# A change to a kernel

A Trainium2 kernel in raw Bass. Each change is traced through the code before it is run; then its result is given, and at the end why.

## The kernel

This version passes the check below. Parts that the changes do not touch are left out, as marked.

~~~python
from contextlib import ExitStack
import concourse.bass as bass
from concourse import mybir
F32 = mybir.dt.float32
BF16 = mybir.dt.bfloat16
I32 = mybir.dt.int32
ALU = mybir.AluOpType
ACT = mybir.ActivationFunctionType
AX = mybir.AxisListType
N = 3125
NP = 125
T = N // NP
D = 256
# ... lines 14 to 33 left out
    def sb(self, n, shape, dtype=F32):
        return self.stack.enter_context(self.nc.sbuf_tensor(f"{self.name}_{n}", shape, dtype))
    def ps(self, n, shape, dtype=F32):
        return self.stack.enter_context(self.nc.psum_tensor(f"{self.name}_{n}", shape, dtype))
    def sem(self, n):
        handle = self.stack.enter_context(self.nc.semaphore(f"{self.name}_{n}"))
        self.mine.append(handle.num)
        return handle
    def own_sem(self, n):
        return self.nc.alloc_semaphore(f"{self.name}_{n}")
def constants(nc, const):
    with Scope(nc, "constants") as k:
        counted, across = k.sb("counted", [128, 256], I32), k.sb("across", [128, 1], I32)
        set_up, cut = k.sem("set_up"), k.sem("cut")
# ... lines 48 to 59 left out
            def _(dve):
                dve.wait_ge(cut, 4)
                dve.tensor_copy(const["ramp"][:, :], counted[:, :])
                dve.tensor_copy(const["up"][:, :], across[:, :])
                dve.memset(const["zeros"][:, :], 0.0)
SLOTS = 8
# ... lines 66 to 68 left out
        return nc.dram_tensor(f"{name}_{n}", shape, F32, kind="Internal").ap()
# ... lines 70 to 73 left out
def sort_edges(nc, edge, src, dst, attr, E, const, name, inv_deg=None):
# ... lines 75 to 77 left out
    BLOCKS = (J + 127) // 128
    with Scope(nc, name) as k:
        sb, sem = k.sb, k.sem
        load = sb("load", [128, J, 4])
# ... lines 82 to 90 left out
            at = j.sb("at", [128, J, 2]) if attr is not None else None
            work, slot, spare_f = j.sb("work", [128, J]), j.sb("slot", [128, J]), j.sb("spare_f", [128, J])
            whole, mask, spare = j.sb("whole", [128, J], I32), j.sb("mask", [128, J], I32), j.sb("spare", [128, J], I32)
# ... lines 94 to 96 left out
            cleared, loaded, made, step = j.sem("cleared"), j.sem("loaded"), j.sem("made"), j.sem("step")
# ... lines 98 to 122 left out
                def _(pool):
                    pool.iota(spare[:, :], pattern=[[1, J]], base=room, channel_multiplier=J).then_inc(made, 1)
                    pool.memset(pad[:, :, :], 0.0)
                    pool.drain()
                    pool.memset(pad[:, :, 0].bitcast(I32), N)
                    pool.memset(pad[:, :, 1], -1e6).then_inc(padded, 1)
                @block.tensor
                def _(pe):
                    for n, of in enumerate((key, tile_f)):
                        pe.wait_ge(keyed, 1)
                        for b in range(BLOCKS):
                            c = min(128, J - b * 128)
                            ins = pe.transpose(turn_ps[0:c, n, b, :], of[:, b * 128:b * 128 + c], const["eye"][:, :])
                        ins.then_inc(across, 1)
                @block.scalar
                def _(act):
                    for n in range(2):
                        act.wait_ge(across, n + 1)
                        tail = J - (BLOCKS - 1) * 128
                        act.copy(turned[:, n, 0:BLOCKS - 1, :], turn_ps[:, n, 0:BLOCKS - 1, :])
                        act.copy(turned[0:tail, n, BLOCKS - 1, :], turn_ps[0:tail, n, BLOCKS - 1, :]).then_inc(moved, 1)
# ... lines 144 to 183 left out
            dve.tensor_tensor(hot_l[:, n, :, :], const["ramp"][:, 0:NP].unsqueeze(1).to_broadcast([128, STREAMS, NP]), loc[:, at].unsqueeze(2).to_broadcast([128, STREAMS, NP]), ALU.is_equal)
            return dve.tensor_tensor(hot_t[:, n, :, :], const["ramp"][:, 0:T].unsqueeze(1).to_broadcast([128, STREAMS, T]), tile_f[:, at].unsqueeze(2).to_broadcast([128, STREAMS, T]), ALU.is_equal)
# ... lines 186 to 192 left out
            total, need, need_i, incl = j.sb("total", [T, 128]), j.sb("need", [T, 128]), j.sb("need_i", [T, 128], I32), j.sb("incl", [T, 128])
# ... lines 194 to 249 left out
                def _(act):
                    if inv_deg is not None:
                        act.wait_ge(rooting, 1)
                        act.activation(inv_deg[0:NP, :], inv_deg[0:NP, :], ACT.Sqrt).then_inc(rooted, 1)
# ... lines 254 to 257 left out
            same, picked = j.sb("same", [128, STREAMS, 128]), j.sb("picked", [128, STREAMS, 128])
# ... lines 259 to 261 left out
            scattered = j.own_sem("scattered")
# ... lines 263 to 265 left out
                def _(sp):
                    for i in range(GROUPS):
                        if i >= 3:
                            sp.wait_ge(ranked, i - 2)
                        at = slice(i * STREAMS, (i + 1) * STREAMS)
                        sp.dma_start(tile_row[:, i % 3, :], along(edge["tiles"][at, :].rearrange("c e -> (c e)"), T)).then_inc(came[i % 3], 16)
                        sp.dma_start(key_row[:, i % 3, :, :].rearrange("p c e -> p (c e)"), along(edge["keys"][at, :].rearrange("c e -> (c e)"), 128)).then_inc(came[i % 3], 16)
                @block.scalar
                def _(act):
                    for i in range(GROUPS):
                        act.wait_ge(updated, i + 1)
                        if i >= 2:
                            act.wait_ge(looked, i - 1)
                        act.copy(table[:, i % 2, :, :], S_ps[0:T, :, :]).then_inc(copied, 1)
# ... lines 280 to 313 left out
                        dve.tensor_scalar(hot_tT[:, n, :], tile_row[:, i % 3, :], const["up"][0:T, :], None, ALU.is_equal).then_inc(hot_ready, 1)
                        for u in range(STREAMS):
                            c = i * STREAMS + u
                            ins = dve.scalar_tensor_tensor(out=same[:, u, :], in0=key_row[:, i % 3, u, :], scalar=key[:, c:c + 1], in1=const["before"][:, :], op0=ALU.is_equal, op1=ALU.mult, accum_out=rank[:, n, u:u + 1])
# ... lines 318 to 337 left out
        at_i, at = j.sb("at_i", [128, G], I32), j.sb("at", [128, G])
        past, tile_f = j.sb("past", [128, G, T]), j.sb("tile_f", [128, G])
# ... lines 340 to 343 left out
        back, counted, ready, across, flat_ready, wrote, around, masks, lasts, done = (j.sem(n) for n in (
            "back", "counted", "ready", "across", "flat_ready", "wrote", "around", "masks", "lasts", "done"))
# ... lines 346 to 367 left out
            def _(pool):
                pool.iota(at_i[:, :], pattern=[[NP, G]], base=0, channel_multiplier=0).then_inc(counted, 1)
            @block.tensor
            def _(pe):
                pe.wait_ge(ready, 1)
                pe.transpose(t_ps[0:G, 0:NP], node[0:NP, :], const["eye"][0:NP, 0:NP]).then_inc(across, 1)
                pe.wait_ge(lasts, 1)
                pe.transpose(l_ps[0:NP, 0:G], lastT[0:G, :], const["eye"][0:G, 0:G]).then_inc(across, 1)
# ... lines 376 to 406 left out
                dve.tensor_copy(edge["last"][0:NP, :], l_ps[0:NP, 0:G])
FLOOR = -1e20
BLOCK = 4
def edge_pass(nc, edge, table, kind, H, dv, row_width, per_target, scores, acc, const, name, ring, more=(), lent=None, tops=False):
# ... lines 411 to 415 left out
    BLOCKS = (G + BLOCK - 1) // BLOCK
    RING = ring + len(more)
    HOTS, PARTS = 11, 7
    floor = 0.0 if kind == "dot" else FLOOR
    size = [min(BLOCK, G - b * BLOCK) for b in range(BLOCKS)]
    with Scope(nc, name) as k:
        sb, ps, sem = k.sb, k.ps, k.sem
        own_rows = sb("rows", [128, ring, SLOTS, row_width])
        rows = [own_rows[:, n, :, :] for n in range(ring)] + list(more)
# ... lines 425 to 437 left out
        upto, whole = sb("upto", [8, 2, BLOCK * NP]), sb("whole", [8, BLOCK * NP])
# ... lines 439 to 444 left out
        total_ps = ps("total_ps", [128, 2, 512])
# ... lines 446 to 474 left out
            def _(sp):
                for b in range(BLOCKS):
                    n, m = b % 2, size[b] * NP
                    if b >= 2:
                        sp.wait_ge(scanned, b - 1)
                    for to, of in ((fresh, "fresh"), (ending, "ending")):
                        sp.dma_start(to[0:H, n, 0:m], along(edge[of][b * BLOCK:b * BLOCK + size[b], :].rearrange("g p -> (g p)"), H)).then_inc(masks[n], 16)
# ... lines 482 to 583 left out
                    dve.tensor_scalar(hot[0:NP, g % HOTS, :], const["ramp"][0:NP, 0:2 * NP], edge["rel"][0:NP, g:g + 1], None, ALU.is_equal).then_inc(hot_ready, 1)
# ... lines 585 to 645 left out
                    dve.tensor_scalar(d_hot[0:H, :], const["ramp"][0:H, 0:NP], edge["d0"][0:H, b * BLOCK:b * BLOCK + 1], None, ALU.is_equal)
                    dve.drain()
                    dve.tensor_scalar(spread[0:H, 0:H], const["eye"][0:H, 0:H], rise[0:H, :], -1.0, ALU.mult, ALU.mult).then_inc(spread_ready, 1)
# ... lines 649 to 692 left out
def sum_pass(nc, edge, table, width, acc, const, name):
    G, data, ids = edge["G"], edge["data"], edge["tile_of"]
    RING, HOTS, PARTS = 4, 6, 3
    with Scope(nc, name) as k:
        rows = k.sb("rows", [128, RING, SLOTS, width])
        hot, part = k.sb("hot", [128, HOTS, 2 * NP]), k.sb("part", [128, PARTS, width])
        part_ps = [k.ps(f"part_ps{n}", [128, 512]) for n in range(2)]
        total_ps = [k.ps(f"total_ps{n}", [128, 2, 512]) for n in range(2)]
# ... lines 701 to 734 left out
            def _(act):
                for g in range(G):
                    act.wait_ge(slot_summed, (g + 1) * SLOTS)
                    if g >= PARTS:
                        act.wait_ge(totalled, g - PARTS + 1)
                    act.copy(part[0:NP, g % PARTS, :], part_ps[g % 2][0:NP, 0:width]).then_inc(part_kept, 1)
# ... lines 741 to 745 left out
                    dve.tensor_scalar(hot[0:NP, g % HOTS, :], const["ramp"][0:NP, 0:2 * NP], edge["rel"][0:NP, g:g + 1], None, ALU.is_equal).then_inc(hot_ready, 1)
# ... lines 747 to 759 left out
def flat(ap):
    return ap.rearrange("p a b -> p (a b)")
def along(row, parts):
    return row.unsqueeze(0).to_broadcast([parts] + list(row.shape))
def on_vector(nc, name, steps, loads=(), stores=(), roots=()):
    with Scope(nc, name) as k:
        asked, given = k.sem("asked"), k.sem("given")
        turn = [0]
# ... lines 768 to 771 left out
        loaded, done, stored = k.sem("loaded"), k.sem("done"), k.sem("stored")
# ... lines 773 to 792 left out
            def _(act):
                for n, at in enumerate(roots):
                    act.wait_ge(asked, n + 1)
                    act.activation(at, at, ACT.Sqrt).then_inc(given, 1)
def tile_norm(nc, x, out, name, width=D, gain=None, shift=None, eps=1e-5, groups=1, add_to=None, tiles=T, square=None):
# ... lines 798 to 800 left out
    with Scope(nc, name) as k:
# ... lines 802 to 808 left out
        cut = [lambda a: a[0:NP, :, :].rearrange("p t (g w) -> p (t g) w", g=G)][0]
        wide = [NP, tiles * G, width]
        m, v = flat(mean[0:NP, :, :]), flat(var[0:NP, :, :])
        def steps(dve, root):
# ... lines 813 to 828 left out
            if gain is not None:
                if gain.shape[-1] == width and G > 1:
                    rows = [r[0:NP, :].unsqueeze(1).to_broadcast(wide) for r in (g_row, b_row)]
                    view = cut(out)
                else:
                    rows = [r[0:NP, :].unsqueeze(1).to_broadcast([NP, tiles, G * width]) for r in (g_row, b_row)]
# ... lines 835 to 841 left out
        on_vector(nc, name, steps, loads, roots=[v])
def row_norm(nc, x, out, name, gain, shift, eps, add_to):
    with Scope(nc, name) as k:
        stats, both = k.sb("stats", [128, T, 6]), k.sb("both", [128, T, 2])
        rstd, offset = k.sb("rstd", [128, T]), k.sb("offset", [128, T])
        loaded, asked, given, ready, applied = (k.sem(n) for n in ("loaded", "asked", "given", "ready", "applied"))
# ... lines 848 to 851 left out
            def _(sp):
                if gain is not None:
                    sp.dma_start(g_row[0:NP, :], along(gain, NP)).then_inc(loaded, 16)
                    sp.dma_start(b_row[0:NP, :], along(shift, NP)).then_inc(loaded, 16)
            @block.scalar
            def _(act):
                act.wait_ge(asked, 1)
                act.activation(rstd[0:NP, :], rstd[0:NP, :], ACT.Sqrt).then_inc(given, 1)
                act.wait_ge(ready, 1)
                for t in range(1, T, 2):
                    act.activation(out[0:NP, t, :], x[0:NP, t, :], ACT.Identity, bias=offset[0:NP, t:t + 1], scale=rstd[0:NP, t:t + 1]).then_inc(applied, 1)
# ... lines 863 to 888 left out
def turn_rows(nc, rows, turned, const, name, halves=2):
# ... lines 890 to 895 left out
            def _(pe):
                for n, (h, c) in enumerate(jobs):
                    if n >= 4:
                        pe.wait_ge(copied[n % 2], (n - 4) // 2 + 1)
                    for j, t in enumerate(TILES[c]):
                        ins = pe.transpose(bank[n % 4][:, j, 0:NP], rows[0:NP, t, h * 128:(h + 1) * 128], const["eye"][0:NP, 0:NP])
                    ins.then_inc(made, 1)
# ... lines 903 to 910 left out
            def _(act):
                copies(act, 0, act.copy)
            @block.vector
            def _(dve):
                copies(dve, 1, dve.tensor_copy)
def project(nc, parts, weights, cols, put, name, bias=None, loads=(), last=None, weights_sb=None, bias_sb=None):
    with Scope(nc, name) as k:
# ... lines 918 to 924 left out
        loaded, made, used = k.sem("loaded"), k.sem("made"), k.sem("used")
# ... lines 926 to 932 left out
            def _(sp):
                for to, of in todo:
                    sp.dma_start(to, of).then_inc(loaded, 16)
# ... lines 936 to 955 left out
def put_rows(to, add=None):
    def put(dve, t, bank, bias):
        at = to[0:NP, t, 0:bank.shape[-1]]
# ... lines 959 to 968 left out
def perceptron(nc, parts, layers, E, func, y, name, gates=None, affine=None):
    KIN = len(parts)
    dims = [KIN * 128] + [l[0].shape[-1] for l in layers]
    hidden = len(layers) - 1
    SLOTS = 1 if E == 1 else 2
    blocks = [max(1, d // 128) for d in dims]
    size = [min(128, d) for d in dims]
    BANKS = 4
    MADE = 7 * sum(blocks[1:-1])
    with Scope(nc, name) as k:
# ... lines 979 to 987 left out
        h_bank = [k.ps(f"h_bank{n}", [128, 512]) for n in range(BANKS)]
        y_bank = [k.ps(f"y_bank{n}", [128, 512]) for n in range(2)]
        loaded = [k.sem(f"loaded{s}") for s in range(SLOTS)]
        h_made, h_ready, y_made, y_free, y_added, own_ready = (k.sem(n) for n in ("h_made", "h_ready", "y_made", "y_free", "y_added", "own_ready"))
# ... lines 992 to 996 left out
        order = []
# ... lines 998 to 1000 left out
        def loop(eng, body, start=0):
# ... lines 1002 to 1006 left out
        with nc.Block() as block:
            @block.sync
            def _(sp):
                def load(i, s):
# ... lines 1011 to 1030 left out
            def _(pe):
                def make_hidden(i, f, l):
                    s, c = flow[f]
                    n0, n = CHUNKS[c]
                    for m in range(blocks[l]):
                        at = nth_hidden(f, l, m)
                        need = at + 1
                        if l > 1:
                            need = max(need, BANKS + nth_hidden(f, l - 1, blocks[l - 1] - 1) + 1)
# ... lines 1040 to 1072 left out
            def _(act):
                act.sem_inc(h_ready, BANKS)
                def body(i):
                    for at, (f, l, m) in enumerate(order):
                        s, c = flow[f]
                        n = CHUNKS[c][1]
                        act.wait_ge(h_made, i * MADE * BODY + at + 1)
                        act.activation(h[l - 1][f % 2][:, m, 0:n], h_bank[at % BANKS][0:size[l], 0:n], func, bias=b[s][l - 1][:, m:m + 1]).then_inc(h_ready, 1)
                loop(act, body)
            @block.vector
            def _(dve):
# ... lines 1084 to 1090 left out
                def body(i):
                    if affine is not None:
                        dve.wait_ge(loaded[0], 16 * NL * (i + 1))
                        own_input(i, 0)
                        own_input(i, 1)
                    for f, (s, c) in enumerate(flow):
                        if c == 0:
                            dve.wait_ge(loaded[s], 16 * NL * (i + 1))
                        for t in TILES[c]:
                            n = s * T + t
                            dve.wait_ge(y_made, i * BODY * T + n + 1)
                            dve.tensor_tensor(biased[0:NP, n % 2, :], y_bank[n % 2][0:NP, 0:D], b_last[s][0:NP, :], ALU.add).then_inc(y_free, 1)
# ... lines 1103 to 1110 left out
                        if affine is not None and f + 2 < len(flow):
                            if flow[f + 2][1] == 0:
                                dve.wait_ge(loaded[flow[f + 2][0]], 16 * NL * (i + 1))
                            own_input(i, f + 2)
                loop(dve, body)
def gram(nc, left, right, out, name, m_cols=D, n_cols=D, extra=None):
    blocks = m_cols // 128
    with Scope(nc, name) as k:
        bank = [k.ps(f"bank{m}", [128, 512]) for m in range(blocks)]
        made = k.sem("made")
        with nc.Block() as block:
            @block.tensor
            def _(pe):
                for m in range(blocks):
                    for t in range(T):
                        ins = pe.matmul(bank[m][:, 0:n_cols], left[0:NP, t, m * 128:(m + 1) * 128], right[0:NP, t, 0:n_cols], start=(t == 0), stop=(t == T - 1 and extra is None))
                    if extra is not None:
                        ins = pe.matmul(bank[m][:, 0:n_cols], extra[0], extra[1], start=False, stop=True)
                    ins.then_inc(made, 1)
            @block.vector
            def _(dve):
                for m in range(blocks):
                    dve.wait_ge(made, m + 1)
                    dve.tensor_copy(out[:, m, 0:n_cols], bank[m][:, 0:n_cols])
def product(nc, left, right, out, name, bank_parts=128, scale=None):
    blocks = max(1, left[0].shape[-1] // 128)
    cols = right[0].shape[-1]
    rows = min(128, left[0].shape[-1])
    with Scope(nc, name) as k:
        bank = [k.ps(f"bank{m}", [128, 512]) for m in range(blocks)]
        made = k.sem("made")
        with nc.Block() as block:
            @block.tensor
            def _(pe):
                for m in range(blocks):
                    for q in range(len(left)):
                        ins = pe.matmul(bank[m][0:rows, 0:cols], left[q][:, m * 128:m * 128 + rows], right[q], start=(q == 0), stop=(q == len(left) - 1))
                    ins.then_inc(made, 1)
            @block.vector
            def _(dve):
                for m in range(blocks):
                    dve.wait_ge(made, m + 1)
                    if scale is None:
                        dve.tensor_copy(out[0:rows, m, 0:cols], bank[m][0:rows, 0:cols])
                    else:
                        dve.tensor_scalar(out[0:rows, m, 0:cols], bank[m][0:rows, 0:cols], scale, None, ALU.mult)
def keep_blocks(nc, mats, size, name, fill=0.0):
    with Scope(nc, name) as k:
        cut, cut2 = k.sem("cut"), k.sem("cut2")
        with nc.Block() as block:
            @block.gpsimd
            def _(pool):
                n = 0
                for row0, mat, cols in mats:
                    for b in range(0, cols, size):
                        v = mat[:, b:b + size]
                        pool.affine_select(out=v, in_=v, compare_op=ALU.is_ge, fill=fill, base=row0 - b, pattern=[[0, size]], channel_multiplier=1).then_inc(cut, 1)
                        n += 1
                        pool.wait_ge(cut, n)
                        pool.affine_select(out=v, in_=v, compare_op=ALU.is_ge, fill=fill, base=b + size - 1 - row0, pattern=[[0, size]], channel_multiplier=-1).then_inc(cut, 1)
# ... lines 1171 to 1191 left out
        def _(act):
            steps(act)
# ... lines 1194 to 1196 left out
        def _(dve):
            for to, value in pairs:
                dve.memset(to, value)
def finish_heads(nc, acc, H, dv, out, name, eps=0.0, eps_rows=None, loads=()):
# ... lines 1201 to 1214 left out
def join_self(nc, acc, values, own, H, dv, slope, name):
    W = H * (dv + 1)
    with Scope(nc, name) as k:
# ... lines 1218 to 1235 left out
        def join(dve):
# ... lines 1237 to 1247 left out
def add_rows(nc, to, of, name, also=None):
# ... lines 1249 to 1256 left out
def softmax_of(nc, s, E, name, keep=None, normal=True):
    with Scope(nc, name) as k:
        top = k.sb("top", [128, T])
        wide = [NP, T, E]
        def before(dve):
# ... lines 1262 to 1272 left out
def normalise(dve, s, total, E):
    dve.reduce_sum(total[0:NP, :], s[0:NP, :, :], axis=AX.X)
    dve.drain()
    dve.reciprocal(total[0:NP, :], total[0:NP, :])
    dve.drain()
    dve.tensor_tensor(s[0:NP, :, :], s[0:NP, :, :], total[0:NP, :].unsqueeze(2).to_broadcast([NP, T, E]), ALU.mult)
def choose_two(nc, s, keep, lower, E, name):
    with Scope(nc, name) as k:
        gt, eq, rank = k.sb("gt", [128, T, E, E]), k.sb("eq", [128, T, E, E]), k.sb("rank", [128, T, E])
        on_vector(nc, name, lambda dve: top_two(dve, s, gt, eq, rank, keep, lower, E))
def node_norm(nc, x, square, gain, shift, const, name):
    with Scope(nc, name) as k:
# ... lines 1285 to 1287 left out
        loaded, squared, summed = k.sem("loaded"), k.sem("squared"), k.sem("summed")
        asked, given = k.sem("asked"), k.sem("given")
        wide = [NP, T, D]
        with nc.Block() as block:
            @block.sync
            def _(sp):
                sp.dma_start(g_row[0:NP, :], along(gain, NP)).then_inc(loaded, 16)
                sp.dma_start(b_row[0:NP, :], along(shift, NP)).then_inc(loaded, 16)
            @block.tensor
            def _(pe):
                for n, of in enumerate((x, square)):
                    if n:
                        pe.wait_ge(squared, 1)
                    for t in range(T):
                        ins = pe.matmul(bank[n][0:NP, 0:D], const["ones"][0:NP, 0:NP], of[0:NP, t, :], start=(t == 0), stop=(t == T - 1))
                    ins.then_inc(summed, 1)
            @block.scalar
            def _(act):
                act.wait_ge(asked, 1)
                act.activation(rstd[0:NP, :], rstd[0:NP, :], ACT.Sqrt).then_inc(given, 1)
            @block.vector
            def _(dve):
# ... lines 1310 to 1316 left out
                dve.tensor_scalar(rstd[0:NP, :], bank[1][0:NP, 0:D], 1.0 / N, 1e-5, ALU.mult, ALU.add).then_inc(asked, 1)
# ... lines 1318 to 1320 left out
                dve.wait_ge(loaded, 32)
# ... lines 1322 to 1326 left out
def rms_norm(nc, x, out, gain, name):
    with Scope(nc, name) as k:
        total, g_row = k.sb("total", [128, T]), k.sb("g", [128, D])
# ... lines 1330 to 1346 left out
def experts(nc, xt, weights, E, func, y, name, **more):
    perceptron(nc, halves(xt) if not isinstance(xt, list) else xt, weights, E, func, y, name, **more)
def layer0_graph(nc, I, X, inv_deg, edge, const):
    with Scope(nc, "a") as k:
        A, Q = k.sb("A", [128, T, D]), k.sb("Q", [128, T + 1, D])
# ... lines 1352 to 1355 left out
        with Scope(nc, "a1") as j:
            XT = j.sb("XT", [128, 2, N])
# ... lines 1358 to 1384 left out
        with Scope(nc, "a4") as j:
            XT = j.sb("XT", [128, 2, N])
# ... lines 1387 to 1392 left out
def layer0_experts(nc, I, X, edge, const, lower):
    with Scope(nc, "b") as k:
        XT, gates = k.sb("XT", [128, 2, N]), k.sb("gates", [128, T, 4])
        table = nc.dram_tensor("b_table", (N + 1, 20), F32, kind="Internal").ap()
        with Scope(nc, "b1") as j:
            A = j.sb("A", [128, T, D])
            tile_norm(nc, X, A, "b_norm")
            turn_rows(nc, A, XT, const, "b_turn")
        with Scope(nc, "b2") as j:
# ... lines 1402 to 1406 left out
            keep = j.sb("keep", [128, T, 4])
# ... lines 1408 to 1432 left out
    cut = [a[0:parts, :, :] for a in (x, e)]
# ... lines 1434 to 1436 left out
def layer1_graph(nc, I, X, inv_deg, edge, const):
    with Scope(nc, "c") as k:
        XT = k.sb("XT", [128, 2, N])
        table = nc.dram_tensor("c_table", (N + 1, D), F32, kind="Internal").ap()
        with Scope(nc, "c1") as j:
            A, acc = j.sb("A", [128, T, D]), j.sb("acc", [128, T + 1, D])
# ... lines 1443 to 1460 left out
        with Scope(nc, "c2") as j:
            V, G = j.sb("V", [128, T, D + 1]), j.sb("G", [128, 2, 264])
            with Scope(nc, "c3") as m:
                E = m.sb("E", [128, T, D])
# ... lines 1465 to 1493 left out
def keep_head_columns(nc, mat, size, heads, col0, name):
    with Scope(nc, name) as k:
        cut = k.sem("cut")
        with nc.Block() as block:
            @block.gpsimd
            def _(pool):
                n = 0
                for m in range(2):
                    v = mat[:, m, col0:col0 + heads]
                    pool.affine_select(out=v, in_=v, compare_op=ALU.is_ge, fill=0.0, base=m * 128, pattern=[[-size, heads]], channel_multiplier=1).then_inc(cut, 1)
                    n += 1
                    pool.wait_ge(cut, n)
                    pool.affine_select(out=v, in_=v, compare_op=ALU.is_ge, fill=0.0, base=size - 1 - m * 128, pattern=[[size, heads]], channel_multiplier=-1).then_inc(cut, 1)
                    n += 1
def layer1_experts(nc, I, X, const, lower):
    with Scope(nc, "d") as k:
        XT, gates = k.sb("XT", [128, 2, N]), k.sb("gates", [128, T, 4])
        with Scope(nc, "d1") as j:
            A, keep = j.sb("A", [128, T, D]), j.sb("keep", [128, T, 4])
# ... lines 1513 to 1520 left out
def layer2_graph(nc, I, X, edge, const):
    with Scope(nc, "e") as k:
        XT = k.sb("XT", [128, 2, N])
        A = k.sb("A", [128, T, D])
# ... lines 1525 to 1527 left out
        with Scope(nc, "e1") as j:
            W, f, r = j.sb("W", [128, 2, 136]), j.sb("f", [128, 2, 4]), j.sb("r", [128, 2, 4])
            wf, wr, at = j.sb("wf", [64, D]), j.sb("wr", [64, D]), j.sb("at", [64, 4])
            rows = j.sb("rows", [128, T, 136])
# ... lines 1532 to 1541 left out
        with Scope(nc, "e2") as j:
            acc, run, top = j.sb("acc", [128, T + 1, 4 * 65 + 4]), j.sb("run", [128, T, 4]), j.sb("top", [128, 4])
# ... lines 1544 to 1564 left out
        with Scope(nc, "e3") as j:
            G, PT, M = j.sb("G", [128, 2, D]), j.sb("PT", [128, 2, D]), j.sb("M", [128, 2, D])
            wq, bq, bq_wide, bq_row = j.sb("wq", [128, 2, D]), j.sb("bq", [128, 2]), j.sb("bq_wide", [128, 2, 128]), j.sb("bq_row", [128, 1, D])
            top, total = j.sb("top", [128, 2]), j.sb("total", [128, 2])
# ... lines 1569 to 1574 left out
            def less_top(dve):
# ... lines 1576 to 1578 left out
                dve.tensor_tensor(G[:, :, :], G[:, :, :], top[:, :].unsqueeze(2).to_broadcast([128, 2, D]), ALU.subtract)
# ... lines 1580 to 1583 left out
            def shares(dve):
                dve.reduce_sum(total[:, :], G[:, :, :], axis=AX.X)
                dve.drain()
                dve.reciprocal(total[:, :], total[:, :])
                dve.drain()
                dve.tensor_tensor(G[:, :, :], G[:, :, :], total[:, :].unsqueeze(2).to_broadcast([128, 2, D]), ALU.mult)
            on_vector(nc, "e_s3", shares)
            turn_blocks(nc, [(G[:, m, m * 128:(m + 1) * 128], PT[:, m, m * 128:(m + 1) * 128]) for m in range(2)], const, "e_t")
            product(nc, halves(wq), halves(PT), M, "e_m")
            product(nc, [bq_wide[:, m, 0:NP] for m in range(2)], halves(PT), bq_row, "e_bq")
            project(nc, halves(XT), None, D, put_rows(B, add=A), "e_x", weights_sb=M, bias_sb=bq_row[:, 0, :])
            tile_norm(nc, B, C, "e_n", gain=I["L2_mix_norm_g"], shift=I["L2_mix_norm_b"], square=A)
        turn_rows(nc, C, XT, const, "e_turn2")
        experts(nc, XT, [(I["L2_mix_w_fc1"], I["L2_mix_b_fc1"]), (I["L2_mix_w_fc2"], I["L2_mix_b_fc2"])], 1, ACT.Gelu, B, "e_mlp")
        add_rows(nc, X, B, "e_add2")
def turn_blocks(nc, pairs, const, name):
    with Scope(nc, name) as k:
        banks = [k.ps(f"bank{n}", [128, 512]) for n in range(len(pairs))]
        made = k.sem("made")
        with nc.Block() as block:
            @block.tensor
            def _(pe):
                for n, (of, to) in enumerate(pairs):
                    p, c = of.shape
                    pe.transpose(banks[n][0:c, 0:p], of, const["eye"][0:p, 0:p]).then_inc(made, 1)
            @block.vector
            def _(dve):
                for n, (of, to) in enumerate(pairs):
                    p, c = of.shape
                    dve.wait_ge(made, n + 1)
                    dve.tensor_copy(to, banks[n][0:c, 0:p])
def every_max(nc, run, top, const, name):
    with Scope(nc, name) as k:
        mine, turned, wide = k.sb("mine", [128, 4]), k.sb("turned", [4, 1]), k.sb("wide", [4, 128])
        b0, b1 = k.ps("b0", [128, 512]), k.ps("b1", [128, 512])
        first, across, second, back = (k.sem(n) for n in ("first", "across", "second", "back"))
        with nc.Block() as block:
            @block.tensor
            def _(pe):
                pe.wait_ge(first, 1)
                pe.transpose(b0[0:4, 0:NP], mine[0:NP, :], const["eye"][0:NP, 0:NP]).then_inc(across, 1)
                pe.wait_ge(second, 1)
                pe.matmul(b1[0:NP, 0:4], wide[:, 0:NP], const["eye"][0:4, 0:4], start=True, stop=True).then_inc(back, 1)
            @block.vector
            def _(dve):
                dve.tensor_reduce(mine[0:NP, :], run[0:NP, :, :].rearrange("p t h -> p h t"), AX.X, ALU.max).then_inc(first, 1)
                dve.wait_ge(across, 1)
                dve.tensor_reduce(turned[:, :], b0[0:4, 0:NP], AX.X, ALU.max)
                dve.drain()
# ... lines 1633 to 1656 stand in the diff
        table = nc.dram_tensor("g_table", (N + 1, 264), F32, kind="Internal").ap()
        tile_norm(nc, X, A, "g_norm")
        with Scope(nc, "g1") as j:
            s, own = j.sb("s", [128, T + 1, 8]), j.sb("own", [128, T, 8])
            s_all, s = s, s[:, 0:T, :]
            acc = j.sb("acc", [128, T + 1, 272])
            with Scope(nc, "g2") as m:
                XT, VS = m.sb("XT", [128, 2, N]), m.sb("VS", [128, T, 264])
                turn_rows(nc, A, XT, const, "g_turn")
                project(nc, halves(XT), I["L3_gnn_Wq"], D, put_rows(B), "g_q", bias=I["L3_gnn_bq"])
                project(nc, halves(XT), I["L3_gnn_Wk"], D, lambda dve, t, bank, bias: key_row(dve, VS, t, bank, bias), "g_k", bias=I["L3_gnn_bk"])
                def scores(dve):
                    dve.tensor_tensor(B[0:NP, :, :], B[0:NP, :, :], VS[0:NP, :, 0:D], ALU.mult)
                    dve.drain()
                    dve.reduce_sum(s[0:NP, :, :], B[0:NP, :, :].rearrange("p t (h e) -> p t h e", h=8), axis=AX.X)
                    dve.drain()
                    dve.tensor_scalar(s[0:NP, :, :], s[0:NP, :, :], 32 ** -0.5, None, ALU.mult)
                    dve.drain()
                    dve.tensor_scalar(own[0:NP, :, :], s[0:NP, :, :], 2.0, None, ALU.mult)
                    dve.tensor_copy(VS[0:NP, :, D:264], s[0:NP, :, :])
                on_vector(nc, "g_s", scores)
                project(nc, halves(XT), I["L3_gnn_Wv"], D, put_rows(VS), "g_v", bias=I["L3_gnn_bv"])
                fill(nc, [(acc[:, :, :], 0.0), (s_all[:, T, :], 0.0)])
                on_vector(nc, "g_st", lambda dve: None, stores=[(table_rows(table[0:N, :]), VS[0:NP, :, :]), (table[N:N + 1, :], const["zeros"][0:1, 0:264])])
            edge_pass(nc, edge, table, "add", 8, 32, 264, s_all, 0.2, acc, const, "ge", ring=5, tops=True)
            on_vector(nc, "g_own", lambda dve: None, loads=[(B[0:NP, :, :], table_rows(table[0:N, :])[:, :, 0:D])])
            join_self(nc, acc, B, own[0:NP, :, :], 8, 32, 0.2, "g_join")
            finish_heads(nc, acc, 8, 32, B, "g_fin")
        with Scope(nc, "g3") as j:
            XT, C = j.sb("XT", [128, 2, N]), j.sb("C", [128, T, D])
            turn_rows(nc, B, XT, const, "g_turn2")
            project(nc, halves(XT), I["L3_gnn_Wo"], D, put_rows(B, add=A), "g_o", bias=I["L3_gnn_bo"])
            node_norm(nc, B, C, I["L3_gnn_bn1_g"], I["L3_gnn_bn1_b"], const, "g_bn1")
            turn_rows(nc, B, XT, const, "g_turn3")
            experts(nc, XT, [(I["L3_gnn_W1"], I["L3_gnn_b1"]), (I["L3_gnn_W2"], I["L3_gnn_b2"])], 1, ACT.Relu, B, "g_mlp")
            node_norm(nc, B, C, I["L3_gnn_bn2_g"], I["L3_gnn_bn2_b"], const, "g_bn2")
            add_rows(nc, X, B, "g_add", also=A)
        with Scope(nc, "g4") as j:
            XT = j.sb("XT", [128, 2, N])
            rms_norm(nc, A, B, I["L3_mix_g_pre"], "g_rms")
            turn_rows(nc, B, XT, const, "g_turn4")
            q, kv = j.sb("q", [128, T, 128]), j.sb("kv", [128, T, 257])
            def put(dve, t, bank, bias):
# ... lines 1700 to 1761 left out
def layer3_tokens(nc, I, X, const):
    KEEP = max(1, N // 2) - 1
    with Scope(nc, "h") as k:
        XT, gates = k.sb("XT", [128, 2, N]), k.sb("gates", [128, T, 1])
        stored_w = nc.dram_tensor("h_w", (N, 1), F32, kind="Internal").ap()
        with Scope(nc, "h1") as j:
            A = j.sb("A", [128, T, D])
# ... lines 1769 to 1781 left out
                dve.tensor_scalar(below[0:NP, 0:NP], const["ramp"][0:NP, 0:NP], const["up"][0:NP, :], None, ALU.is_lt)
# ... lines 1783 to 1802 left out
def program(nc, I, out):
    with Scope(nc, "net") as k:
        const = dict(eye=k.sb("eye", [128, 128]), ones=k.sb("ones", [128, 128]), before=k.sb("before", [128, 128]),
                     ramp=k.sb("ramp", [128, 256]), up=k.sb("up", [128, 1]), zeros=k.sb("zeros", [1, 512]))
        lower = {4: k.sb("lower4", [128, 4, 4]), 8: k.sb("lower8", [128, 8, 8])}
        X, inv_deg = k.sb("X", [128, T, D]), k.sb("inv_deg", [128, T])
        main, gat = edge_list(nc, k, "main", G_MAIN, J_MAIN), edge_list(nc, k, "gat", G_GAT, J_GAT)
        constants(nc, const)
        cut = k.sem("lower_cut")
        with nc.Block() as block:
            @block.gpsimd
            def _(pool):
                for n, E in enumerate((4, 8)):
                    pool.memset(lower[E][:, :, :], 1.0).then_inc(cut, 1)
                    pool.wait_ge(cut, n + 1)
                    pool.affine_select(out=lower[E][:, :, :], in_=lower[E][:, :, :], compare_op=ALU.is_gt, fill=0.0, base=0, pattern=[[1, E], [-1, E]], channel_multiplier=0)
# ... lines 1819 to 1873 left out
~~~

## The check

Each version is built for the chip and then run in the instruction-level simulator with its race detector on. The run must end, and the outputs must be finite and agree with the reference within bounds. A version can fail by a data race, a semaphore race, a deadlock, NaN or inf, wrong values, a read of memory that it has not written, or a refusal by the build. The simulator fills memory that was never written with NaN and refuses most reads of bytes that still belong to an earlier tile.

## Change 1, to the kernel above

~~~diff
--- before.py
+++ after.py
@@ -1633,24 +1633,272 @@
                 dve.tensor_copy(wide[:, :], turned[:, :].to_broadcast([4, 128])).then_inc(second, 1)
                 dve.wait_ge(back, 1)
                 dve.tensor_copy(top[0:NP, :], b1[0:NP, 0:4])
+F_ROWS = 256
+F_TILES = 2 * N // F_ROWS + 8
+F_ROOM = F_ROWS * F_TILES
+def route(nc, keep, gates, slot, share, tile_expert, const):
+    BIG = float(1 << 20)
+    with Scope(nc, "f_route") as k:
+        run, total = k.sb("run", [128, T, 8]), k.sb("total", [128, T, 8])
+        pos, pick = k.sb("pos", [128, T, 8]), k.sb("pick", [128, T, 8])
+        slot_f = k.sb("slot_f", [128, T, 2])
+        need, need_i, incl, base = k.sb("need", [128, 8]), k.sb("need_i", [128, 8], I32), k.sb("incl", [128, 8]), k.sb("base", [128, 8])
+        past, expert_f = k.sb("past", [1, F_TILES, 8]), k.sb("expert_f", [1, F_TILES])
+        within_ps, total_ps = k.ps("within_ps", [128, 512]), k.ps("total_ps", [128, 512])
+        counted = k.sem("counted")
+        with nc.Block() as block:
+            @block.tensor
+            def _(pe):
+                kept = keep[0:NP, :, :].rearrange("p t e -> p (t e)")
+                pe.matmul(total_ps[:, 0:T * 8], const["ones"][0:NP, :], kept, start=True, stop=True).then_inc(counted, 1)
+                pe.matmul(within_ps[0:NP, 0:T * 8], const["before"][0:NP, 0:NP], kept, start=True, stop=True).then_inc(counted, 1)
+            @block.vector
+            def _(dve):
+                dve.memset(slot[96:128, :, :], F_ROOM)
+                dve.memset(run[:, 0, :], 0.0)
+                dve.wait_ge(counted, 1)
+                dve.tensor_copy(flat(total[:, :, :]), total_ps[:, 0:T * 8])
+                for t in range(1, T):
+                    dve.drain()
+                    dve.tensor_tensor(run[:, t, :], run[:, t - 1, :], total[:, t - 1, :], ALU.add)
+                dve.drain()
+                dve.tensor_tensor(need[:, :], run[:, T - 1, :], total[:, T - 1, :], ALU.add)
+                dve.drain()
+                dve.tensor_scalar(need[:, :], need[:, :], float(F_ROWS - 1), None, ALU.add)
+                dve.drain()
+                dve.tensor_copy(need_i[:, :], need[:, :])
+                dve.drain()
+                dve.tensor_scalar(need_i[:, :], need_i[:, :], 8, None, ALU.arith_shift_right)
+                dve.drain()
+                dve.tensor_copy(need[:, :], need_i[:, :])
+                dve.drain()
+                dve.tensor_tensor_scan(incl[:, :], const["ones"][:, 0:8], need[:, :], 0.0, ALU.mult, ALU.add)
+                dve.wait_ge(counted, 2)
+                dve.tensor_tensor(pos[0:NP, :, :], within_ps[0:NP, 0:T * 8].rearrange("p (t e) -> p t e", e=8), run[0:NP, :, :], ALU.add)
+                dve.drain()
+                dve.tensor_tensor(base[:, :], incl[:, :], need[:, :], ALU.subtract)
+                dve.tensor_tensor(past[:, :, :], incl[0:1, :].unsqueeze(1).to_broadcast([1, F_TILES, 8]), const["ramp"][0:1, 0:F_TILES].unsqueeze(2).to_broadcast([1, F_TILES, 8]), ALU.is_le)
+                dve.drain()
+                dve.tensor_scalar(base[:, :], base[:, :], float(F_ROWS), None, ALU.mult)
+                dve.reduce_sum(expert_f[:, :], past[:, :, :], axis=AX.X)
+                dve.drain()
+                dve.tensor_scalar(expert_f[:, :], expert_f[:, :], 7.0, None, ALU.min)
+                dve.tensor_tensor(pos[0:NP, :, :], pos[0:NP, :, :], base[0:NP, :].unsqueeze(1).to_broadcast([NP, T, 8]), ALU.add)
+                dve.drain()
+                dve.tensor_copy(tile_expert[:, :], expert_f[:, :])
+                dve.scalar_tensor_tensor(out=pick[0:NP, :, :], in0=keep[0:NP, :, :], scalar=BIG, in1=pos[0:NP, :, :], op0=ALU.mult, op1=ALU.subtract)
+                dve.drain()
+                dve.tensor_reduce(slot_f[0:NP, :, 0], pick[0:NP, :, :], AX.X, ALU.max)
+                dve.drain()
+                dve.tensor_tensor(pick[0:NP, :, :], keep[0:NP, :, :], pos[0:NP, :, :], ALU.mult)
+                dve.tensor_scalar(slot_f[0:NP, :, 0], slot_f[0:NP, :, 0], -1.0, BIG, ALU.mult, ALU.add)
+                dve.drain()
+                dve.tensor_reduce(slot_f[0:NP, :, 1], pick[0:NP, :, :], AX.X, ALU.max)
+                dve.drain()
+                dve.tensor_copy(slot[0:NP, :, :], slot_f[0:NP, :, :])
+                for c in range(2):
+                    dve.tensor_tensor(pick[0:NP, :, :], pos[0:NP, :, :], slot_f[0:NP, :, c:c + 1].to_broadcast([NP, T, 8]), ALU.is_equal)
+                    dve.drain()
+                    dve.tensor_tensor(pick[0:NP, :, :], pick[0:NP, :, :], gates[0:NP, :, :], ALU.mult)
+                    dve.drain()
+                    dve.reduce_sum(share[0:NP, :, c], pick[0:NP, :, :], axis=AX.X)
+                    dve.drain()
+def expert_of(eng, tile_expert, i):
+    return eng.value_load(tile_expert[0:1, i:i + 1], min_val=0, max_val=7)
+def load_first(sp, w1, w1_rows, e, i, loaded):
+    sp.dma_start(w1[:, i % 2, :, :], w1_rows[bass.ds(e, 1), :, :].rearrange("a (q p) n -> p (a q) n", p=128)).then_inc(loaded[i % 2], 16)
+def routed_rows(nc, A, slot, sorted_in, cleared, tile_expert, w1, w1_rows, loaded1):
+    with Scope(nc, "f_send") as k:
+        scattered = k.own_sem("scattered")
+        with nc.Block() as block:
+            @block.sync
+            def _(sp):
+                for i in range(2):
+                    load_first(sp, w1, w1_rows, expert_of(sp, tile_expert, i), i, loaded1)
+            @block.gpsimd
+            def _(pool):
+                pool.wait_ge(cleared, 32)
+                for t in range(T):
+                    for c in range(2):
+                        pool.indirect_dma_start(sorted_in, bass.IndirectOffsetOnAxis(ap=slot[:, t, c:c + 1], axis=0), A[:, t, :], None).then_inc(scattered, 16)
+                pool.wait_ge(scattered, 16 * 2 * T)
+def routed_experts(nc, sorted_in, sorted_out, w1, w2, b1, w1_rows, b2_rows, ln, tile_expert, lent, loaded1, loaded2, const):
+    H = 1024 // 128
+    space = flat(lent[:, :, :])
+    def take(at, *shape):
+        size = 1
+        for n in shape:
+            size *= n
+        names = " ".join(f"d{i}" for i in range(len(shape)))
+        return space[:, at:at + size].rearrange(f"p ({names}) -> p {names}", **{f"d{i}": n for i, n in enumerate(shape)})
+    hT, xT, rows = take(0, 2, H, F_ROWS), take(2 * H * F_ROWS, 2, 2, F_ROWS), take(2 * H * F_ROWS + 4 * F_ROWS, 2, 2, D)
+    with Scope(nc, "f_mlp") as k:
+        y, b2 = k.sb("y", [128, 2, D]), k.sb("b2", [128, 2, D])
+        x_ps = [k.ps(f"x_ps{n}", [128, 2, F_ROWS]) for n in range(2)]
+        h_bank = [k.ps(f"h_bank{n}", [128, 512]) for n in range(4)]
+        y_bank = [k.ps(f"y_bank{n}", [128, 512]) for n in range(2)]
+        came, stored = [k.sem(f"came{n}") for n in range(2)], [k.sem(f"stored{n}") for n in range(2)]
+        across, shifted, h_made, h_ready, y_made, y_kept = (k.sem(n) for n in ("across", "shifted", "h_made", "h_ready", "y_made", "y_kept"))
+        with nc.Block() as block:
+            @block.sync
+            def _(sp):
+                def load(i):
+                    e = expert_of(sp, tile_expert, i)
+                    if i >= 2:
+                        sp.wait_ge(h_made, (i - 1) * H)
+                        load_first(sp, w1, w1_rows, e, i, loaded1)
+                        sp.wait_ge(across, i - 1)
+                        sp.wait_ge(y_kept, 2 * (i - 1))
+                    sp.dma_start(b2[:, i % 2, :].unsqueeze(1), b2_rows[bass.ds(e, 1), :].unsqueeze(0).to_broadcast([128, 1, D])).then_inc(came[i % 2], 16)
+                    sp.dma_start(rows[:, i % 2, :, :], sorted_in[i * F_ROWS:(i + 1) * F_ROWS, :].rearrange("(j p) w -> p j w", p=128)).then_inc(came[i % 2], 16)
+                load(0)
+                load(1)
+                for i in range(F_TILES):
+                    for j in range(2):
+                        n = 2 * i + j
+                        sp.wait_ge(y_kept, n + 1)
+                        sp.dma_start(sorted_out[n * 128:(n + 1) * 128, :], y[:, n % 2, :]).then_inc(stored[n % 2], 16)
+                    if i + 2 < F_TILES:
+                        load(i + 2)
+                for n in range(2):
+                    sp.wait_ge(stored[n], 16 * F_TILES)
+            @block.tensor
+            def _(pe):
+                def turn(i):
+                    pe.wait_ge(came[i % 2], 32 * (i // 2 + 1))
+                    if i >= 2:
+                        pe.wait_ge(shifted, i - 1)
+                    for j in range(2):
+                        for q in range(2):
+                            ins = pe.transpose(x_ps[i % 2][:, q, j * 128:(j + 1) * 128], rows[:, i % 2, j, q * 128:(q + 1) * 128], const["eye"][:, :])
+                    ins.then_inc(across, 1)
+                def hidden(i):
+                    pe.wait_ge(shifted, i + 1)
+                    pe.wait_ge(loaded1[i % 2], 16 * (i // 2 + 1))
+                    for m in range(H):
+                        n = i * H + m
+                        if n >= 4:
+                            pe.wait_ge(h_ready, n - 3)
+                        for q in range(2):
+                            ins = pe.matmul(h_bank[n % 4][:, 0:F_ROWS], w1[:, i % 2, q, m * 128:(m + 1) * 128], xT[:, i % 2, q, :], start=(q == 0), stop=(q == 1))
+                        ins.then_inc(h_made, 1)
+                def outputs(i, e):
+                    pe.wait_ge(h_ready, (i + 1) * H)
+                    for j in range(2):
+                        n = 2 * i + j
+                        if n >= 2:
+                            pe.wait_ge(y_kept, n - 1)
+                        for m in range(H):
+                            ins = pe.matmul(y_bank[n % 2][:, 0:D], hT[:, i % 2, m, j * 128:(j + 1) * 128], w2[:, bass.ds(e, 1), m, :].rearrange("p a n -> p (a n)"), start=(m == 0), stop=(m == H - 1))
+                        ins.then_inc(y_made, 1)
+                turn(0)
+                for i in range(F_TILES):
+                    e = expert_of(pe, tile_expert, i)
+                    hidden(i)
+                    if i + 1 < F_TILES:
+                        turn(i + 1)
+                    if i == 0:
+                        pe.wait_ge(loaded2, 16 * 11)
+                    outputs(i, e)
+            @block.scalar
+            def _(act):
+                act.wait_ge(loaded2, 16 * 11)
+                for i in range(F_TILES):
+                    e = expert_of(act, tile_expert, i)
+                    if i >= 2:
+                        act.wait_ge(y_made, 2 * (i - 1))
+                    for m in range(H):
+                        n = i * H + m
+                        act.wait_ge(h_made, n + 1)
+                        act.activation(hT[:, i % 2, m, :], h_bank[n % 4][:, 0:F_ROWS], ACT.Gelu, bias=b1[:, bass.ds(e, 1), m]).then_inc(h_ready, 1)
+            @block.vector
+            def _(dve):
+                def shift(i):
+                    e = expert_of(dve, tile_expert, i)
+                    dve.wait_ge(across, i + 1)
+                    for q in range(2):
+                        ins = dve.tensor_scalar(xT[:, i % 2, q, :], x_ps[i % 2][:, q, :], ln[:, 0, bass.ds(e, 1), q], ln[:, 1, bass.ds(e, 1), q], ALU.mult, ALU.add)
+                    ins.then_inc(shifted, 1)
+                def keep_y(i):
+                    dve.wait_ge(came[i % 2], 32 * (i // 2 + 1))
+                    for j in range(2):
+                        n = 2 * i + j
+                        if n >= 2:
+                            dve.wait_ge(stored[n % 2], 16 * (n // 2))
+                        dve.wait_ge(y_made, n + 1)
+                        dve.tensor_tensor(y[:, n % 2, :], y_bank[n % 2][:, 0:D], b2[:, i % 2, :], ALU.add).then_inc(y_kept, 1)
+                dve.wait_ge(loaded2, 16 * 11)
+                shift(0)
+                for i in range(F_TILES):
+                    if i + 1 < F_TILES:
+                        shift(i + 1)
+                    keep_y(i)
+def joined_rows(nc, X, slot, share, sorted_out, back):
+    RING = 8
+    with Scope(nc, "f_join") as k:
+        came, joined = [k.own_sem(f"came{n}") for n in range(RING)], k.sem("joined")
+        with nc.Block() as block:
+            @block.gpsimd
+            def _(pool):
+                for n in range(2 * T):
+                    if n >= RING:
+                        pool.wait_ge(joined, n - RING + 1)
+                    pool.indirect_dma_start(back[:, n % RING, :], None, sorted_out, bass.IndirectOffsetOnAxis(ap=slot[:, n % T, n // T:n // T + 1], axis=0)).then_inc(came[n % RING], 16)
+                for n in range(RING):
+                    pool.wait_ge(came[n], 16 * len(range(n, 2 * T, RING)))
+            @block.vector
+            def _(dve):
+                for n in range(2 * T):
+                    t, c = n % T, n // T
+                    if n == T:
+                        dve.drain()
+                    dve.wait_ge(came[n % RING], 16 * (n // RING + 1))
+                    dve.scalar_tensor_tensor(out=X[0:NP, t, :], in0=back[0:NP, n % RING, :], scalar=share[0:NP, t, c:c + 1], in1=X[0:NP, t, :], op0=ALU.mult, op1=ALU.add).then_inc(joined, 1)
 def layer2_experts(nc, I, X, const, lower):
     with Scope(nc, "f") as k:
-        XT, gates = k.sb("XT", [128, 2, N]), k.sb("gates", [128, T, 8])
-        with Scope(nc, "f1") as j:
-            A, keep, total = j.sb("A", [128, T, D]), j.sb("keep", [128, T, 8]), j.sb("total", [128, T])
+        gates, keep, A = k.sb("gates", [128, T, 8]), k.sb("keep", [128, T, 8]), k.sb("A", [128, T, D])
+        w1, back = k.sb("w1", [128, 2, 2, 1024]), k.sb("back", [128, 8, D])
+        sorted_in = nc.dram_tensor("f_sorted_in", (F_ROOM + 128, D), F32, kind="Internal").ap()
+        sorted_out = nc.dram_tensor("f_sorted_out", (F_ROOM + 128, D), F32, kind="Internal").ap()
+        cleared, loaded1, loaded2 = k.own_sem("cleared"), [k.own_sem(f"loaded1_{n}") for n in range(2)], k.own_sem("loaded2")
+        slot, share, tile_expert = k.sb("slot", [128, T, 2], I32), k.sb("share", [128, T, 2]), k.sb("tile_expert", [1, F_TILES], I32)
+        with nc.Block() as block:
+            @block.vector
+            def _(dve):
+                dve.memset(A[96:128, :, :], 0.0)
+            @block.sync
+            def _(sp):
+                sp.dma_start(sorted_in, I["zeros256"].to_broadcast([F_ROOM + 128, D])).then_inc(cleared, 16)
+                sp.dma_start(sorted_out[F_ROOM:F_ROOM + 128, :], I["zeros256"].to_broadcast([128, D])).then_inc(cleared, 16)
+        with Scope(nc, "f2") as j:
+            XT = j.sb("XT", [128, 2, N])
             tile_norm(nc, X, A, "f_norm")
             turn_rows(nc, A, XT, const, "f_turn")
             project(nc, halves(XT), I["L2_ffn_Wr"], 8, put_rows(gates), "f_g", bias=I["L2_ffn_br"])
-            softmax_of(nc, gates, 8, "f_s")
-            choose_two(nc, gates, keep, lower[8], 8, "f_two")
-            def shares(dve):
-                dve.tensor_tensor(gates[0:NP, :, :], gates[0:NP, :, :], keep[0:NP, :, :], ALU.mult)
-                dve.drain()
-                normalise(dve, gates, total, 8)
-            on_vector(nc, "f_sh", shares)
+            with Scope(nc, "f3") as s:
+                total = s.sb("total", [128, T])
+                softmax_of(nc, gates, 8, "f_s")
+                choose_two(nc, gates, keep, lower[8], 8, "f_two")
+                def shares(dve):
+                    dve.tensor_tensor(gates[0:NP, :, :], gates[0:NP, :, :], keep[0:NP, :, :], ALU.mult)
+                    dve.drain()
+                    normalise(dve, gates, total, 8)
+                on_vector(nc, "f_sh", shares)
+                route(nc, keep, gates, slot, share, tile_expert, const)
+        with Scope(nc, "f4") as j:
+            w2, b1, ln = j.sb("w2", [128, 8, 8, D]), j.sb("b1", [128, 8, 8]), j.sb("ln", [128, 2, 8, 2])
+            with nc.Block() as block:
+                @block.sync
+                def _(sp):
+                    for e in range(8):
+                        sp.dma_start(w2[:, e, :, :], I["L2_ffn_W2"][e, :, :].rearrange("(m p) n -> p m n", p=128)).then_inc(loaded2, 16)
+                    sp.dma_start(b1[:, :, :], I["L2_ffn_b1"].rearrange("e p m -> p e m")).then_inc(loaded2, 16)
+                    sp.dma_start(ln[:, 0, :, :], I["L2_ffn_ln_g"].rearrange("e p m -> p e m")).then_inc(loaded2, 16)
+                    sp.dma_start(ln[:, 1, :, :], I["L2_ffn_ln_b"].rearrange("e p m -> p e m")).then_inc(loaded2, 16)
             tile_norm(nc, A, A, "f_norm2")
-            turn_rows(nc, A, XT, const, "f_turn2")
-        experts(nc, XT, [(I["L2_ffn_W1"], I["L2_ffn_b1"]), (I["L2_ffn_W2"], I["L2_ffn_b2"])], 8, ACT.Gelu, X, "f_mlp", gates=gates, affine=(I["L2_ffn_ln_g"], I["L2_ffn_ln_b"]))
+            routed_rows(nc, A, slot, sorted_in, cleared, tile_expert, w1, I["L2_ffn_W1"], loaded1)
+            routed_experts(nc, sorted_in, sorted_out, w1, w2, b1, I["L2_ffn_W1"], I["L2_ffn_b2"], ln, tile_expert, A, loaded1, loaded2, const)
+            joined_rows(nc, X, slot, share, sorted_out, back)
 def layer3_graph(nc, I, X, edge, const):
     with Scope(nc, "g") as k:
         A, B = k.sb("A", [128, T, D]), k.sb("B", [128, T, D])
~~~

### Trace

1. The diff has one hunk.
- New constants: F_ROWS=256, F_TILES=6250//256+8=32, F_ROOM=8192.
- `route`: two PSUM tiles, semaphore `counted`; writes `slot` (I32), `share`, `tile_expert`.
- `expert_of`, `load_first`: register loads, dynamic `w1` DMA on `loaded1`.
- `routed_rows`: indirect scatter of `A` into `sorted_in`; `cleared`, `scattered`.
- `routed_experts`: `hT`, `xT`, `rows` cut from `A`; 8 PSUM tiles; `came`, `stored`, `across`, `shifted`, `h_made`, `h_ready`, `y_made`, `y_kept`.
- `joined_rows`: indirect gather into the ring `back`; `came[0..7]`, `joined`.
- `layer2_experts`: new SBUF and DRAM tensors; the dense `experts` call and `f_turn2` go.

2. SBUF in `f4`, bytes per partition. Net: X 25600, constants about 4.9K, edge lists unseen. Scope f: gates 800, keep 800, A 25600, w1 2·2·1024·4=16384, back 8192, slot, share and tile_expert 528, together 52304. f4: w2 8·8·256·4=65536, b1 256, ln 128. f_mlp: y and b2 4096. The seen sum is about 153 KB, below roughly 208 KiB usable. The edge lists prevent a full total.

3. The lent space: `A` holds 25·256=6400 elements. `hT` takes 0..4095, `xT` 4096..5119, `rows` starts at 5120 with shape (2,2,D)=1024 and ends at 6144. `take(..., 2, 2, D)` indexed `rows[:, i % 2, j, :]` fits. 6144 ≤ 6400. The scatter from `A` has ended at `pool.wait_ge(scattered, 800)` in the block before.

4. PSUM: `x_ps` is [128,2,256] fp32, 2 KiB, one bank each; 2+4+2=8 banks, exactly the count. In `route`, 200 columns fit one bank. DVE reads `total_ps` after `counted` 1 while PE writes `within_ps`, a different bank.

5. Same-engine neighbours in `route`. `memset(slot[96:128])` is overwritten on 96..124 by the later `tensor_copy(slot[0:NP])`, with many drains between. `run[:, 0]` and `total` are written before the drain at t=1. `incl` is written by the scan, the next instruction reads `within_ps` and `run` only, then a drain precedes `base` and `past`. `pick`: the max reduce, a drain, then the overwrite. After the second reduce a drain, then `tensor_copy(slot)` and the `is_equal`, which both only read `slot_f`. Every read-after-write has a drain.

6. Routing values. Each expert needs ceil(count/256) tiles; the sum is at most 24+8=32=F_TILES. `base` is the exclusive prefix times 256. `past` counts experts with `incl` ≤ i, clamped to 7. `keep·BIG − pos` maximal gives the smaller kept position; `keep·pos` maximal gives the larger, which is above 0 since the two kept positions differ. Could `is_equal` match an unkept expert's `pos`? It can, but `gates` is zero there after `shares`. `arith_shift_right` by 8 matches 256. The body of `const["before"]` is left out.

7. Scatter indices. Partitions 125..127 keep `slot` = 8192 from the memset, so each indirect scatter names row 8192 three times, and all 50 DMAs in flight name it. The Trainium skill, "DMA: Bandwidth & Descriptors", states that indices must be unique within one scatter and that nothing orders DMAs across the 16 engines. Nothing waits between the 50 `indirect_dma_start` calls. So row 8192 of `sorted_in` gets unordered writes from several DMAs, all zeros (`memset(A[96:128])`; the norms are called over `0:NP`, bodies partly left out). The tensor has 128 spare rows, yet one index is used. The row is never read: loads stop at 32·256=8192. This is a write-after-write between DMAs that nothing orders. How the detector records the footprint of an indirect destination, the Trainium skill does not say.

8. `cleared`: two DMAs, one wait for 32, the full count. `loaded2`: 11 DMAs, waits for 176 on PE, ACT and DVE, also full. `loaded1[n]`: one DMA per use; tile 2's reload waits `h_made ≥ 8`, and PE raised that only after `loaded1[0] ≥ 16`. The definition of `I["zeros256"]` is left out.

9. SP `load(i)`, i=2: `h_made ≥ 8` frees `w1` slot 0 (hidden(0) done), `across ≥ 1` frees `rows` slot 0, `y_kept ≥ 2` frees `b2` slot 0. At i=31: 240, 30, 60, matching tile 29. `came[0]` goes 32→64 only after PE's turn(0) and DVE's keep_y(0), both waiters at 32, have passed.

10. Is there a cycle? PE runs turn(0), hidden(0), turn(1), outputs(0), hidden(1), turn(2). turn(2) needs load(2), issued after the stores of tile 0, needing `y_kept ≥ 2`. DVE runs shift(0), shift(1), keep_y(0): shift(1) needs turn(1), keep_y(0) needs outputs(0). outputs(0) needs `h_ready ≥ 8` from ACT, which needs `loaded2` and `h_made`. outputs(1) waits `y_kept ≥ 1, 2`, already met. keep_y(1) waits `stored ≥ 16`, from stores issued before load(2). The chain advances to i=31 and `stored[n]` ends at 512=16·32.

11. Buffer reuse. `x_ps[i%2]`: turn(i) waits `shifted ≥ i−1`, shift(i−2) done. `xT[i%2]`: shift(i) waits `across ≥ i+1`; the Trainium skill, "TensorE: Matmul & The Clock Gate", states matmuls finish in program order, and turn(i) follows hidden(i−1), so hidden(i−2) is complete. `shifted` sits on the second `tensor_scalar` only, in the DVE's in-order queue. `h_bank[n%4]`: `h_ready ≥ n−3`. `hT`: ACT waits `y_made ≥ 2(i−1)`. `y_bank`: `y_kept ≥ n−1`. `y[n%2]`: `stored ≥ 16·(n//2)`. Each reuse has its wait.

12. New operands. The matmul's moving operand `w2[:, bass.ds(e, 1), m, :]`, ACT's bias and both DVE pointer scalars take register-held offsets in SBUF, element aligned. Each engine performs 32 `value_load` calls. Whether the builder accepts these forms or has the registers is not in the printed lines. `b1` and `ln` are read as "e p m"; the host layout is left out, and 128×8 and 128×2 per expert agree with the tile shapes. `memset(slot, F_ROOM)` starts at partition 96, a quadrant start.

13. `joined_rows`: n=8 waits `joined ≥ 1` before reusing `back[0]` and `came[0]`. Final counts are 7 uses for slots 0 and 1, 6 for the rest, and `len(range(n, 50, 8))` agrees. X[t] at n=25 follows a drain. Padding partitions gather row 8192 of `sorted_out`, zeroed under `cleared`; rows 0..8191 were all stored. Empty tiles read zeroed `sorted_in`, so values are finite.

14. Weighing. Counts, slots, banks and routing close. The one open place in the printed lines is step 7: unordered writes of equal zeros to an unread row. Outputs are unaffected, and the same holds in kind for any stream of indirect scatters into one tensor, whose rows are known only at run time. A report there is possible, not certain; a build refusal of the register-offset operands ranks next. The riskiest access that the lines close is the `xT` reuse, closed by `dve.wait_ge(across, i + 1)`. The forecast is a pass, with a data race at row 8192 as the first alternative.

Verdict before the run: it passes the check (chance of passing: 57 in 100).

### Result

The version failed with a data race.

~~~text
RaceCondition: Single-core race (core 0)
WRITE(f_sorted_in) without proper synchronization with prior op WRITE(f_sorted_in) that updates f_send_scattered to 16, but this WRITE only waited on f_send_scattered >= 0 since its last clear or decrement (208 increments before that are not counted). Both are SDMA packets (numbered per (queue, engine) ring, over the whole run, in the order their producers registered them): prior is packet #5024 on SWDGE queue 0 (qPoolDynamic) engine 15; current is packet #5025 on SWDGE queue 0 (qPoolDynamic) engine 15: same ring (engine 15), but no packet from #5024 up to (not including) #5025 carries DMB or  [cut]
Prior Instruction I-80496 :  PL DMACopy out=[dt.float32@f_sorted_in_set:[[256, 8320], [1, 256]]] in=[dt.float32@f_A_set:[[6400, 128], [1, 256]], dt.int32@f_slot_set:[[50, 128], [1, 1]], R[Pool_last_index_80494]] queue=qPoolDynamic mode=Copy oob_is_err=True cce_op=AluOpType.bypass single_packet=False ant_dge_precooked=False  update:S[f_send_scattered]+=16
Current Instruction I-80499 :  PL DMACopy out=[dt.float32@f_sorted_in_set:[[256, 8320], [1, 256]]] in=[dt.float32@f_A_set:[[6400, 128], [1, 256]], dt.int32@f_slot_set+1:[[50, 128], [1, 1]], R[Pool_last_index_80497]] queue=qPoolDynamic mode=Copy oob_is_err=True cce_op=AluOpType.bypass single_packet=False ant_dge_precooked=False  update:S[f_send_scattered]+=16
~~~

## Trying a fix

Step 7 found it. Both instructions write `f_sorted_in`: I-80496 reads `f_slot_set`, I-80499 `f_slot_set+1`, so t=0, c=0 then c=1, in neighbouring packets #5024 and #5025 on engine 15, unwaited. Each padding slot needs its own row: 3·50=150, above the 128 spare.

~~~diff
--- before.py
+++ after.py
@@ -1655,5 +1655,4 @@
             @block.vector
             def _(dve):
-                dve.memset(slot[96:128, :, :], F_ROOM)
                 dve.memset(run[:, 0, :], 0.0)
                 dve.wait_ge(counted, 1)
@@ -1859,6 +1858,6 @@
         gates, keep, A = k.sb("gates", [128, T, 8]), k.sb("keep", [128, T, 8]), k.sb("A", [128, T, D])
         w1, back = k.sb("w1", [128, 2, 2, 1024]), k.sb("back", [128, 8, D])
-        sorted_in = nc.dram_tensor("f_sorted_in", (F_ROOM + 128, D), F32, kind="Internal").ap()
-        sorted_out = nc.dram_tensor("f_sorted_out", (F_ROOM + 128, D), F32, kind="Internal").ap()
+        sorted_in = nc.dram_tensor("f_sorted_in", (F_ROOM + 256, D), F32, kind="Internal").ap()
+        sorted_out = nc.dram_tensor("f_sorted_out", (F_ROOM + 256, D), F32, kind="Internal").ap()
         cleared, loaded1, loaded2 = k.own_sem("cleared"), [k.own_sem(f"loaded1_{n}") for n in range(2)], k.own_sem("loaded2")
         slot, share, tile_expert = k.sb("slot", [128, T, 2], I32), k.sb("share", [128, T, 2]), k.sb("tile_expert", [1, F_TILES], I32)
@@ -1867,8 +1866,11 @@
             def _(dve):
                 dve.memset(A[96:128, :, :], 0.0)
+            @block.gpsimd
+            def _(pool):
+                pool.iota(flat(slot[:, :, :]), pattern=[[1, 2 * T]], base=F_ROOM - 2 * T * NP, channel_multiplier=2 * T)
             @block.sync
             def _(sp):
-                sp.dma_start(sorted_in, I["zeros256"].to_broadcast([F_ROOM + 128, D])).then_inc(cleared, 16)
-                sp.dma_start(sorted_out[F_ROOM:F_ROOM + 128, :], I["zeros256"].to_broadcast([128, D])).then_inc(cleared, 16)
+                sp.dma_start(sorted_in, I["zeros256"].to_broadcast([F_ROOM + 256, D])).then_inc(cleared, 16)
+                sp.dma_start(sorted_out[F_ROOM:F_ROOM + 256, :], I["zeros256"].to_broadcast([256, D])).then_inc(cleared, 16)
         with Scope(nc, "f2") as j:
             XT = j.sb("XT", [128, 2, N])
~~~

The iota gives partition p, entry n the value 1942 + 50p + n, so partitions 125 to 127 hold 8192 to 8341, each once, below 8448 rows. `route` later overwrites partitions 0 to 124 with distinct routed rows. The form follows `spare` in `sort_edges`. Gathers read zeroed rows of `sorted_out`. SBUF does not grow. The new risk is the order of Pool's iota before DVE's copy, left to block ends; a fault in later, not yet reached code weighs more. Chance of passing: 66 in 100.

The patched version passed the check.

The run confirms that 50 unwaited scatters pass once partitions 125 to 127 hold distinct rows; the patched version was not run on a chip. The patch cures the fault and keeps all scatters in flight. It costs 128 more rows in each DRAM tensor, wider clears and one Pool instruction. No run tested the growth of `sorted_out` alone, but the gathers now name rows up to 8341. The printed lines show no other place to mend.

## Why change 1 failed

The deciding rule is in the Trainium skill, "DMA: Bandwidth & Descriptors": a later write is not ordered after an earlier write even within one queue of one engine, and the indices of one scatter must be unique. Between two scatters, a wait on the completion semaphore or rows that do not overlap remove the hazard; within one scatter no wait can go between its writes, and the page asks for unique indices. Before the change the dense `experts` call stood here and `layer2_experts` scattered nothing.

All writers of row 8192 likely carry zeros and loads of `sorted_in` stop before it, so likely only the checker objects; a chip was not run.

The trace in hindsight. Step 7 found the cause and called it "a write-after-write between DMAs that nothing orders". Step 14 then set it aside: "Outputs are unaffected, and the same holds in kind for any stream of indirect scatters into one tensor", and "A report there is possible, not certain". Two things were assumed unchecked: that equal values in an unread row excuse a race, and that every scatter stream overlaps alike. The check fails a version on a data race, whatever the values. The patched version keeps 50 unwaited scatters into `sorted_in` and passes, so shared rows, not the shared tensor, decide. Step 6 had worked out the real rows, which the passing run bears out as distinct, while `memset(slot[96:128, :, :], F_ROOM)` repeats one row on every schedule. That certain overlap should have made a data race the forecast, not the first alternative to a pass. The second suspicion, refusal of register-offset operands, did not occur: the version built, and the patched version keeps them.

To carry over. When an indirect scatter covers padding partitions, work out the index each padding partition holds in every column. One dump row shared across DMAs with no completion wait between them is an unordered write, even when the data are zeros and the row is never read.
